# A change to a kernel

A Trainium2 kernel in raw Bass for eight cores. Each change is traced through the code before it is run; then its result is given, and at the end why.

## The inputs

From the reference program:

~~~python
kernel_name = 'mk_seq_postln_d1_jaxref_2048_d12554'
def setup_inputs(seed: int = 0):
    np.random.seed(seed)
    _w = jnp.asarray
    def _L0_attn_setup():
        import jax, jax.numpy as jnp
        import numpy as np
        B, S, H = (4, 2048, 2048)
        key = jax.random.key(seed)
        k1, k2, k3 = jax.random.split(key, 3)
        xav_qkv = float(np.sqrt(6.0 / (H + 3 * H)))
        xav_out = float(np.sqrt(6.0 / (H + H)))
        return {'hidden_states': jax.random.normal(k1, (B, S, H), dtype=jnp.float32), 'w_qkv': jax.random.uniform(k2, (3 * H, H), minval=-xav_qkv, maxval=xav_qkv, dtype=jnp.float32), 'b_qkv': jnp.zeros((3 * H,), dtype=jnp.float32), 'w_out': jax.random.uniform(k3, (H, H), minval=-xav_out, maxval=xav_out, dtype=jnp.float32), 'b_out': jnp.zeros((H,), dtype=jnp.float32)}
    _L0_attn_in = _L0_attn_setup()
    def _L0_ffn_setup():
        import jax, jax.numpy as jnp
        import numpy as np
        BLOCK = 64
        def dequant4bit(q, scale):
            return (q.astype(jnp.float32) - 7.5) * jnp.repeat(scale, BLOCK, axis=1)
        key = jax.random.key(seed)
        ks = jax.random.split(key, 11)
        B, S, D, H, R = (4, 2048, 2048, 8192, 16)
        return {'x1': jax.random.normal(ks[0], (B, S, D), jnp.float32), 'w_up_q': jax.random.randint(ks[1], (H, D), 0, 16, dtype=jnp.int32), 'w_up_scale': jax.random.uniform(ks[2], (H, D // BLOCK), jnp.float32) * 0.02, 'b_up': jax.random.normal(ks[3], (H,), jnp.float32) * 0.01, 'w_up_lora_a': jax.random.normal(ks[4], (D, R), jnp.float32) * 0.02, 'w_up_lora_b': jax.random.normal(ks[5], (R, H), jnp.float32) * 0.02, 'w_down_q': jax.random.randint(ks[6], (D, H), 0, 16, dtype=jnp.int32), 'w_down_scale': jax.random.uniform(ks[7], (D, H // BLOCK), jnp.float32) * 0.02, 'b_down': jax.random.normal(ks[8], (D,), jnp.float32) * 0.01, 'w_down_lora_a': jax.random.normal(ks[9], (H, R), jnp.float32) * 0.02, 'w_down_lora_b': jax.random.normal(ks[10], (R, D), jnp.float32) * 0.02}
    _L0_ffn_in = _L0_ffn_setup()
    _d = {
        "L0_attn_hidden_states": _L0_attn_in["hidden_states"],
        "L0_attn_w_qkv": _L0_attn_in["w_qkv"],
        "L0_attn_b_qkv": _L0_attn_in["b_qkv"],
        "L0_attn_w_out": _L0_attn_in["w_out"],
        "L0_attn_b_out": _L0_attn_in["b_out"],
        "L0_ffn_w_up_q": _L0_ffn_in["w_up_q"],
        "L0_ffn_w_up_scale": _L0_ffn_in["w_up_scale"],
        "L0_ffn_b_up": _L0_ffn_in["b_up"],
        "L0_ffn_w_up_lora_a": _L0_ffn_in["w_up_lora_a"],
        "L0_ffn_w_up_lora_b": _L0_ffn_in["w_up_lora_b"],
        "L0_ffn_w_down_q": _L0_ffn_in["w_down_q"],
        "L0_ffn_w_down_scale": _L0_ffn_in["w_down_scale"],
        "L0_ffn_b_down": _L0_ffn_in["b_down"],
        "L0_ffn_w_down_lora_a": _L0_ffn_in["w_down_lora_a"],
        "L0_ffn_w_down_lora_b": _L0_ffn_in["w_down_lora_b"],
    }
    _x0 = _d["L0_attn_hidden_states"]
    _d["L0_attn_hidden_states"] = jax.random.normal(jax.random.fold_in(jax.random.key(seed), 1), (4, 2048, 2048), dtype=_x0.dtype)
    del _x0
    return _d
~~~

## The kernel

This version passes the check below. Parts that the changes do not touch are left out, as marked.

~~~python
import contextlib
import numpy as np
import concourse.bass as bass
import concourse.mybir as mybir
from concourse.bass_utils import run_bass_kernel_spmd
F32 = mybir.dt.float32
BF16 = mybir.dt.bfloat16
I8 = mybir.dt.int8
AF = mybir.ActivationFunctionType
ALU = mybir.AluOpType
AX = mybir.AxisListType
EPS = 1e-5
D = 2048
T = 2048
TO = 1024
FF = 8192
R = 16
DC = D // 128
NCH = 40
RING = 7
NU = 64
NUNIT = 4 * NU
NW = 4
NQ = 3
NL = 16
LAST = NUNIT - NL
def unit_at(p):
    base = LAST - 3 * NL
    if p < base:
        return p
    g, r = divmod(p - base, 4)
    return base + 3 * g + r if r < 3 else LAST + g
PLACE = {unit_at(p): p for p in range(NUNIT)}
def build_program():
    nc = bass.Bass("TRN2", target_bir_lowering=False)
    RSQH = float(1.0 / np.sqrt(D))
    def din(name, shape, dtype=F32):
        return nc.dram_tensor(name, shape, dtype, kind="ExternalInput")
    xq = din("xq", [128, DC * TO])
    xo = din("xo", [128, DC * TO])
    xn = din("xn", [8, 128, 4096])
    xres = din("xres", [TO, D])
    wq0 = din("wq0", [128, DC * 512])
    wq1 = din("wq1", [6, 128, 4096])
    wk = din("wk", [8, 128, 4096])
    wv = din("wv", [8, 128, 4096])
    wo = din("wo", [8, 128, 4096])
    bq = din("bq", [128, DC])
    bk = din("bk", [128, DC])
    bv = din("bv", [128, DC])
    bo = din("bo", [D])
    ident = din("ident", [128, 128])
    upq = din("upq", [NU, 128, 2048], I8)
# ... lines 54 to 62 left out
    y = nc.dram_tensor("y", [TO, D], F32, kind="ExternalOutput")
    LIMIT = 212800
    ARENA = nc.bump_sbuf(LIMIT)[0]
    SIZE = {F32: 4, BF16: 2, I8: 1}
    top = [0]
    def sb(name, n, dtype, at=None):
        start = top[0] if at is None else at
        end = start + (n * SIZE[dtype] + 31) // 32 * 32
        if at is None:
            top[0] = end
        assert end <= LIMIT, f"{name} overflows sbuf ({end})"
        return nc.alloc_sbuf_tensor_at(name, [128, n], dtype, offset=ARENA + start)
    s_bq, s_bv = sb("s_bq", DC, F32), sb("s_bv", DC, F32)
# ... lines 76 to 98 left out
    KB = 1024
    R1 = top[0]
    R2, R3, R4 = R1 + 32 * KB, R1 + 64 * KB, R1 + 96 * KB
    CH = R1 + 128 * KB
    PW = CH + RING * 8 * KB
    s_xq = sb("s_xq", DC * TO, BF16, R1)
    s_xo = sb("s_xo", DC * TO, BF16, R2)
    s_qt = sb("s_qt", DC * TO, BF16, R3)
    s_qk = sb("s_qk", DC * TO, BF16, R4)
    s_pt = sb("s_pt", DC * TO, BF16, R3)
    s_px = sb("s_px", DC * TO, BF16, R4)
    s_ctx = sb("s_ctx", DC * TO, BF16, R1)
    s_ch = [sb(f"s_ch{i}", 4096, BF16, CH + i * 8 * KB) for i in range(RING)]
    s_p = [sb(f"s_p{i}", T, BF16, PW + i * 4 * KB) for i in range(2)]
    s_h = [sb(f"s_h{i}", D, F32, R2 + i * 8 * KB) for i in range(8)]
    s_bo = sb("s_bo", D, F32, PW)
# ... lines 115 to 120 left out
    s_w = [sb(f"s_w{i}", 2048, BF16, CH + 40 * KB + i * 4 * KB) for i in range(NW)]
    s_l = [sb(f"s_l{i}", 2048, BF16, (R4 if i < 8 else R2) + i % 8 * 4 * KB) for i in range(NL)]
    s_q = [sb(f"s_q{i}", 2048, I8, CH + i * 2 * KB) for i in range(NQ)]
    s_su = [sb(f"s_su{i}", 256, F32, CH + 6 * KB + i * KB) for i in range(2)]
    def cols(b, n):
        return b[:, :].rearrange("p (c o) -> p c o", o=n)
    xq_v, xo_v, qt_v, qk_v = (cols(b, TO) for b in (s_xq, s_xo, s_qt, s_qk))
    pt_v, px_v, ctx_v, xt_v = (cols(b, TO) for b in (s_pt, s_px, s_ctx, s_xt))
    ch512 = [cols(b, 512) for b in s_ch]
    ch256 = [cols(b, 256) for b in s_ch]
    wu_v = [cols(b, 128) for b in s_w]
    wd_v = [cols(b, 512) for b in s_w]
    ld_v = [cols(b, 512) for b in s_l]
    qu_v = [cols(b, 128) for b in s_q]
    qd_v = [cols(b, 512) for b in s_q]
    aup_v, adn_v = cols(s_aup, R), cols(s_adn, R)
    xq_d, xo_d = (t[:, :].rearrange("p (c t) -> p c t", t=TO) for t in (xq, xo))
    wq0_d = wq0[:, :].rearrange("p (c o) -> p c o", o=512)
    def x2(u):
        return (s_x2a if u < 32 else s_x2b)[:, (u % 32) * 512:(u % 32) * 512 + 512]
    with contextlib.ExitStack() as stack:
        en = stack.enter_context
        ps = en(nc.psum_tensor("ps", [128, 4096], F32))
        def bank(b):
            return ps[:, b * 512:(b + 1) * 512]
        def bank16(b):
            return ps[:, b * 512:(b + 1) * 512].bitcast(BF16).rearrange("p (c t) -> p c t", t=128)
        def S(name):
            return en(nc.semaphore(name))
        def SS(name, n):
            return [S(f"{name}{i}") for i in range(n)]
        d_c, d_cc, d_z = S("d_c"), S("d_cc"), S("d_z")
        d_x0, d_w0 = SS("d_x0_", 8), SS("d_w0_", 8)
        d_xo, d_ch, d_xr = S("d_xo"), SS("d_ch", RING), SS("d_xr", 8)
        d_bo, d_bd, d_sd = S("d_bo"), S("d_bd"), S("d_sd")
        d_q, d_su = SS("d_q", NQ), SS("d_su", 2)
        d_ya, d_yb = S("d_ya"), S("d_yb")
        pe_t0, pe_t1 = S("pe_t0"), S("pe_t1")
        pe_r, pe_s, pe_tr = S("pe_r"), S("pe_s"), S("pe_tr")
        pe_o, pe_x = S("pe_o"), S("pe_x")
        pe_l1, pe_l2, pe_u, pe_w, pe_d = S("pe_l1"), S("pe_l2"), S("pe_u"), S("pe_w"), S("pe_d")
        ac_t, ac_tr, ac_exp, ac_std, ac_x = S("ac_t"), S("ac_tr"), S("ac_exp"), S("ac_std"), S("ac_x")
        ac_xb, ac_h = S("ac_xb"), S("ac_h")
        ac_l1, ac_l2, ac_u, ac_y = S("ac_l1"), S("ac_l2"), S("ac_u"), S("ac_y")
        dv_i, dv_t, dv_r, dv_m4, dv_m, dv_mr, dv_nb = (S(n) for n in ("dv_i", "dv_t", "dv_r", "dv_m4", "dv_m", "dv_mr", "dv_nb"))
        dv_rs, dv_n, dv_tr, dv_h, dv_bn, dv_mv, dv_rstd = (S(n) for n in ("dv_rs", "dv_n", "dv_tr", "dv_h", "dv_bn", "dv_mv", "dv_rstd"))
        dv_x, dv_q, dv_d, dv_nmr, dv_y = (S(n) for n in ("dv_x", "dv_q", "dv_d", "dv_nmr", "dv_y"))
        po_b, po_d = S("po_b"), S("po_d")
        def pair(g):
            return g % 4 if g < 32 else (1, 0, 3, 2)[g % 4]
        def key_blocks(qt):
            return (0, 1, 2, 3) if qt < 2 else (2, 3, 0, 1)
        def up_bank(hf, u):
            return (4 * ((u // 4) % 2) + u % 4 + 4 * hf) % 8
        def dn_bank(hf, db, t):
            return (4 * ((db + 1) % 2) + t + 4 * hf) % 8
        def prog_pool(g):
            def chunk(k):
                if k >= RING:
                    if k - RING < 32:
                        g.wait_ge(pe_t1, max(4, 2 * (k - RING) + 2))
                    else:
                        g.wait_ge(pe_o, 8 * ((k - RING - 32) // 2 + 1))
                src = wq1[k - 2] if k < 8 else (wk, xn, wv, wo)[k // 8 - 1][k % 8]
                g.dma_start(s_ch[k % RING][:, :], src).then_inc(d_ch[k % RING], 16)
            for i in range(8):
                g.dma_start(xq_v[:, 2 * i:2 * i + 2, :], xq_d[:, 2 * i:2 * i + 2, :]).then_inc(d_x0[i], 16)
                g.dma_start(ch512[i // 4][:, 2 * (i % 4):2 * (i % 4) + 2, :], wq0_d[:, 2 * i:2 * i + 2, :]).then_inc(d_w0[i], 16)
            chunk(2)
            chunk(3)
            g.dma_start(s_id[:, :], ident[:, :]).then_inc(d_cc, 16)
            g.dma_start(s_bk[:, :], bk[:, :]).then_inc(d_cc, 16)
            g.dma_start(s_aup[:, :], aup[:, :]).then_inc(d_cc, 16)
            g.dma_start(s_adn[:, :], adn[:, :]).then_inc(d_cc, 16)
            for k in range(4, 7):
                chunk(k)
            g.wait_ge(dv_i, 3)
            for j in range(4):
                g.dma_start(s_bupl[32 * j:32 * j + R, :], bupl[j]).then_inc(d_z, 16)
                g.dma_start(s_bdnl[32 * j:32 * j + R, :], bdnl[:, :]).then_inc(d_z, 16)
            for k in range(7, 15):
                chunk(k)
                for c in (2 * (k - 7), 2 * (k - 7) + 1):
                    g.dma_start(xo_v[:, c, :], xo_d[:, c, :]).then_inc(d_xo, 16)
            for k in range(15, 27):
                chunk(k)
            for t in range(8):
                if t == 4:
                    for k in range(27, 34):
                        chunk(k)
                g.wait_ge(d_xr[t], 16)
                g.wait_ge(d_bo, 16)
                g.tensor_tensor(s_h[t][:, :], s_h[t][:, :], s_bo[:, :], ALU.add).then_inc(po_b, 1)
            for k in range(34, NCH):
                chunk(k)
            g.wait_ge(d_bd, 16)
            for t in range(8):
                g.wait_ge(ac_h, t + 1)
                g.tensor_tensor(s_h[t][:, :], s_h[t][:, :], s_bdn[:, :], ALU.add).then_inc(po_d, 1)
        def prog_sync(s):
            s.dma_start(s_bq[:, :], bq[:, :]).then_inc(d_c, 16)
            s.dma_start(s_bv[:, :], bv[:, :]).then_inc(d_c, 16)
            s.dma_start(s_bup[:, :], bup[:, :]).then_inc(d_c, 16)
            s.wait_ge(pe_s, 32)
# ... lines 225 to 227 left out
            s.dma_start(s_bo[:, :], bo[:].partition_broadcast(128)).then_inc(d_bo, 16)
            s.wait_ge(pe_t0, 48)
            s.wait_ge(pe_t1, 48)
            for t in range(4, 8):
                s.dma_start(s_h[t][:, :], xres[t * 128:(t + 1) * 128, :]).then_inc(d_xr[t], 16)
# ... lines 233 to 235 left out
            for p in range(NUNIT):
# ... lines 237 to 243 left out
                if p >= NQ:
                    s.wait_ge(dv_q, p - NQ + 1)
                s.dma_start(s_q[p % NQ][:, :], upq[i] if i < NU else dnq[i - NU]).then_inc(d_q[p % NQ], 16)
                if p == 48:
                    s.wait_ge(po_d, 8)
# ... lines 249 to 253 left out
            s.wait_ge(d_yb, 16 * 8)
        def prog_pe(t):
            def chunk_ready(k):
                t.wait_ge(d_ch[k % RING], 16 * ((k - 2) // RING + 1 if k % RING < 2 else k // RING + 1))
            def mm(b, w, x, first, last):
                return t.matmul(bank(b), w, x, start=first, stop=last)
            for c in range(DC):
                if c % 2 == 0:
                    t.wait_ge(d_x0[c // 2], 16)
                    t.wait_ge(d_w0[c // 2], 16)
                for o in range(4):
                    for qb in range(2):
                        m = mm(2 * o + qb, ch512[c // 8][:, c % 8, o * 128:(o + 1) * 128],
                               xq_v[:, c, qb * 512:qb * 512 + 512], c == 0, c == DC - 1)
                        if c == DC - 1:
                            m.then_inc(pe_t1 if qb else pe_t0, 1)
            def tile(G, k, half, source, ready=None):
                b = 2 * pair(G)
                chunk_ready(k)
                t.wait_ge(ac_t, G - 3)
                t.wait_ge(dv_t, G - 3)
                for c in range(DC):
                    if ready is not None:
                        t.wait_ge(ac_t, ready + c + 1)
                        t.wait_ge(dv_t, ready + c + 1)
                    for qb in range(2):
                        m = mm(b + qb, ch256[k % RING][:, c, half * 128:half * 128 + 128],
                               source[:, c, qb * 512:qb * 512 + 512], c == 0, c == DC - 1)
                        if c == DC - 1:
                            m.then_inc(pe_t1 if qb else pe_t0, 1)
            for G in range(4, 16):
                tile(G, G // 2, G % 2, xq_v)
            for G in range(16, 32):
                tile(G, G // 2, G % 2, qt_v, 0 if G == 16 else None)
            t.wait_ge(ac_t, 31)
            t.wait_ge(d_cc, 16 * 4)
            for qt in range(8):
                for c in range(DC):
                    m = t.matmul(ps[:, 4 * 512 + qt:4 * 512 + qt + 1], qt_v[:, c, qt * 128:(qt + 1) * 128],
                                 s_bk[:, c:c + 1], start=(c == 0), stop=(c == DC - 1))
            m.then_inc(pe_r, 1)
            def transposes(qt):
                t.wait_ge(dv_n, qt + 1)
                for hb in range(2):
                    for i in range(8):
                        kc = 8 * hb + i
                        m = t.transpose(bank16(4 * (qt % 2) + hb)[:, i, :], s_p[qt % 2][:, kc * 128:(kc + 1) * 128], s_id[:, :])
                    m.then_inc(pe_tr, 1)
            t.wait_ge(d_xo, 16 * DC)
            for qt in range(8):
                if qt == 0:
                    t.wait_ge(ac_t, 32)
                    t.wait_ge(dv_t, 32)
                elif qt == 1:
                    t.wait_ge(dv_r, 1)
                else:
                    t.wait_ge(ac_exp, qt - 1)
                for i, kb in enumerate(key_blocks(qt)):
                    if qt >= 2 and i == 2:
                        t.wait_ge(ac_tr, qt - 1)
                        t.wait_ge(dv_tr, qt - 1)
                    for c in range(DC):
# ... lines 316 to 318 left out
                if qt:
                    transposes(qt - 1)
            def px(G, qb):
                k = G // 2
                chunk_ready(k)
                t.wait_ge(ac_tr, 4 * qb + 4)
                t.wait_ge(dv_tr, 4 * qb + 4)
                for c in range(DC):
                    m = mm(2 * pair(G) + qb, ch256[k % RING][:, c, (G % 2) * 128:(G % 2) * 128 + 128],
                           pt_v[:, c, qb * 512:qb * 512 + 512], c == 0, c == DC - 1)
                m.then_inc(pe_t1 if qb else pe_t0, 1)
            t.wait_ge(ac_exp, 7)
            px(32, 0)
            t.wait_ge(ac_tr, 7)
            t.wait_ge(dv_tr, 7)
            px(33, 0)
            transposes(7)
            px(32, 1)
            px(33, 1)
            t.wait_ge(ac_exp, 8)
            t.wait_ge(ac_tr, 8)
            t.wait_ge(dv_tr, 8)
            for G in range(34, 48):
# ... lines 342 to 344 left out
            def norm_transposes(i):
                t.wait_ge(ac_xb, i + 1)
                if i >= 2:
                    t.wait_ge(ac_x, i - 1)
                    t.wait_ge(dv_x, i - 1)
                for hb in range(2):
                    for j in range(8):
                        c = 8 * hb + j
                        m = t.transpose(bank16(4 + 2 * (i % 2) + hb)[:, j, :], s_xb[i % 2][:, c * 128:(c + 1) * 128], s_id[:, :])
                    m.then_inc(pe_x, 1)
            for sl in range(4):
                for i in range(8):
                    h = 8 * sl + i
                    if h < 2:
                        t.wait_ge(dv_t if h else ac_t, 62)
                    elif h == 4:
                        t.wait_ge(dv_t, 64)
                    if h >= 4:
                        t.wait_ge(dv_h, h - 3)
                    for c in range(DC):
                        if i == 0 and c % 8 == 0:
                            chunk_ready(32 + 2 * sl + c // 8)
                        if h == 0:
                            t.wait_ge(ac_t, 48 + c + 1)
                        m = mm(h % 4, ctx_v[:, c, i * 128:(i + 1) * 128], ch512[(32 + 2 * sl + c // 8) % RING][:, c % 8, :],
                               c == 0, c == DC - 1)
                    m.then_inc(pe_o, 1)
                    if sl == 3 and i >= 2:
                        norm_transposes(i - 2)
            t.wait_ge(d_z, 16 * 8)
            for hf in range(2):
                h0 = hf * 512
                t.wait_ge(ac_x, 4 * (hf + 1))
                t.wait_ge(dv_x, 4 * (hf + 1))
                t.wait_ge(dv_h, 32)
# ... lines 380 to 385 left out
                for u in range(NU):
# ... lines 387 to 390 left out
                    if u == 4:
                        if hf:
                            t.wait_ge(dv_d, 16)
                        else:
                            t.wait_ge(ac_x, 8)
                            t.wait_ge(dv_x, 8)
                    if u >= 8:
# ... lines 398 to 431 left out
            for i in range(4):
                for u in range(NU):
                    if i == 0 and u % 4 == 0:
                        t.wait_ge(dv_q, PLACE[LAST + u // 4] + 1)
                    mm(dn_bank(1, 3, i), x2(u)[:, i * 128:(i + 1) * 128], ld_v[u // 4][:, u % 4, :], u == 0, False)
                mm(dn_bank(1, 3, i), s_t2[:, i * 128:(i + 1) * 128], s_bdnl[:, 3 * 512:4 * 512], False, True).then_inc(pe_d, 1)
        def prog_act(a):
            def std(i):
                a.wait_ge(dv_mv, i + 1)
                a.activation(s_std[:, i:i + 1], s_mv[:, 2 * i + 1:2 * i + 2], AF.Sqrt, bias=s_eps[:, 0:1]).then_inc(ac_std, 1)
            def normed(i):
                a.wait_ge(dv_nmr, i + 1)
                if i >= 2:
                    a.wait_ge(pe_x, 2 * (i - 1))
                a.activation(s_xb[i % 2][:, :], s_h[i][:, :], AF.Identity, scale=s_rstd[:, i:i + 1],
                             bias=s_nmr[:, i:i + 1]).then_inc(ac_xb, 1)
            def norm_transposed(i):
                a.wait_ge(pe_x, 2 * i + 1)
                a.activation(xt_v[:, 0:8, i * 128:(i + 1) * 128], bank16(4 + 2 * (i % 2)), AF.Copy).then_inc(ac_x, 1)
            def residual(i):
                a.activation(s_h[i][:, :], s_h[i][:, :], AF.Identity, scale=s_rstd[:, i:i + 1],
                             bias=s_nmr[:, i:i + 1]).then_inc(ac_h, 1)
            def store(i, c0, done):
                a.wait_ge(dv_nmr, 9 + i)
                a.activation(s_h[i][:, c0:D], s_h[i][:, c0:D], AF.Identity, scale=s_rstd[:, 8 + i:9 + i],
                             bias=s_nmr[:, 8 + i:9 + i]).then_inc(ac_y, 1)
                a.wait_ge(ac_y, i + 1)
                a.dma_start(y[i * 128:(i + 1) * 128, c0:D], s_h[i][:, c0:D]).then_inc(done, 16)
            a.wait_ge(d_c, 16 * 3)
            a.wait_ge(dv_i, 3)
            for G in range(32):
                a.wait_ge(pe_t0, G + 1)
                if G < 16:
                    a.activation(qt_v[:, G, 0:512], bank(2 * pair(G)), AF.Identity, bias=s_bq[:, G:G + 1]).then_inc(ac_t, 1)
                else:
                    a.activation(qk_v[:, G - 16, 0:512], bank(2 * pair(G)), AF.Copy).then_inc(ac_t, 1)
            def transposed(qt):
                a.wait_ge(pe_tr, 2 * qt + 1)
                a.activation(pt_v[:, 0:8, qt * 128:(qt + 1) * 128], bank16(4 * (qt % 2)), AF.Copy).then_inc(ac_tr, 1)
            for qt in range(8):
                a.wait_ge(dv_nb, qt + 1)
                if qt >= 2:
                    a.wait_ge(pe_tr, 2 * (qt - 1))
                b = 4 * (qt % 2) * 512
                a.activation(s_p[qt % 2][:, :], ps[:, b:b + 2048], AF.Exp, bias=s_nb[:, qt:qt + 1], scale=RSQH,
                             accum_out=s_sum[:, qt:qt + 1]).then_inc(ac_exp, 1)
                if qt:
                    transposed(qt - 1)
            a.wait_ge(pe_t0, 33)
            a.activation(px_v[:, 0, 0:512], bank(2 * pair(32)), AF.Copy).then_inc(ac_t, 1)
            a.wait_ge(pe_t0, 34)
            a.activation(px_v[:, 1, 0:512], bank(2 * pair(33)), AF.Copy).then_inc(ac_t, 1)
            transposed(7)
            for G in range(34, 64):
                a.wait_ge(pe_t0, G + 1)
                if G < 48:
                    a.activation(px_v[:, G - 32, 0:512], bank(2 * pair(G)), AF.Copy).then_inc(ac_t, 1)
                else:
                    a.activation(ctx_v[:, G - 48, 0:512], bank(2 * pair(G)), AF.Identity, bias=s_bv[:, G - 48:G - 47]).then_inc(ac_t, 1)
            for i in range(8):
                std(i)
                normed(i)
                if i >= 2:
                    norm_transposed(i - 2)
            for hf in range(2):
                b1, b2 = (3 + 4 * hf) % 8, 4 * hf
                a.wait_ge(pe_l1, hf + 1)
                for j in range(4):
                    a.activation(s_t1[32 * j:32 * j + R, :], bank(b1)[0:R, :], AF.Copy).then_inc(ac_l1, 1)
                if hf == 0:
                    norm_transposed(6)
                    norm_transposed(7)
                for u in range(NU):
                    a.wait_ge(pe_u, hf * NU + u + 1)
                    a.activation(x2(u), bank(up_bank(hf, u)), AF.Relu, bias=s_bup[:, u:u + 1]).then_inc(ac_u, 1)
                    if hf == 0 and u % 4 == 3 and 3 < u < 36:
                        residual(u // 4 - 1)
# ... lines 509 to 515 left out
                for j in range(4):
                    a.activation(s_t2[32 * j:32 * j + R, :], bank(b2)[32 * j:32 * j + R, :], AF.Copy).then_inc(ac_l2, 1)
            for i in range(4, 8):
                std(8 + i)
                store(i, 1024, d_yb)
        def prog_dve(v):
            def transposed(qt):
                v.wait_ge(pe_tr, 2 * qt + 2)
                v.tensor_copy(pt_v[:, 8:16, qt * 128:(qt + 1) * 128], bank16(4 * (qt % 2) + 1)).then_inc(dv_tr, 1)
# ... lines 525 to 546 left out
            def stats(k, i, blk):
                v.bn_stats(s_bn[:, (i * 4 + blk) * 6:(i * 4 + blk) * 6 + 6], s_h[i][:, blk * 512:(blk + 1) * 512]).then_inc(dv_bn, 1)
            def moments(k, i):
                v.bn_aggr(s_mv[:, 2 * k:2 * k + 2], s_bn[:, i * 24:(i + 1) * 24]).then_inc(dv_mv, 1)
            def rstd(k):
                v.wait_ge(ac_std, k + 1)
                v.reciprocal(s_rstd[:, k:k + 1], s_std[:, k:k + 1]).then_inc(dv_rstd, 1)
            def offset(k):
                v.wait_ge(dv_rstd, k + 1)
                v.tensor_scalar(s_nmr[:, k:k + 1], s_mv[:, 2 * k:2 * k + 1], s_rstd[:, k:k + 1], -1.0,
                                ALU.mult, ALU.mult).then_inc(dv_nmr, 1)
            def norm_transposed(i):
                v.wait_ge(pe_x, 2 * i + 2)
                v.tensor_copy(xt_v[:, 8:16, i * 128:(i + 1) * 128], bank16(5 + 2 * (i % 2))).then_inc(dv_x, 1)
            def second(i, c1):
                rstd(8 + i)
                offset(8 + i)
                if c1:
                    v.tensor_scalar(s_h[i][:, 0:c1], s_h[i][:, 0:c1], s_mv[:, 16 + 2 * i:17 + 2 * i], s_rstd[:, 8 + i:9 + i],
                                    ALU.subtract, ALU.mult).then_inc(dv_y, 1)
            v.memset(s_eps[:, :], EPS).then_inc(dv_i, 1)
            v.memset(s_bdnl[:, :], 0.0).then_inc(dv_i, 1)
            v.memset(s_t2[:, :], 0.0).then_inc(dv_i, 1)
            v.wait_ge(d_c, 16 * 3)
            for G in range(32):
                v.wait_ge(pe_t1, G + 1)
                if G < 16:
                    v.tensor_scalar(qt_v[:, G, 512:1024], bank(2 * pair(G) + 1), s_bq[:, G:G + 1], None, ALU.add).then_inc(dv_t, 1)
                else:
                    v.tensor_copy(qk_v[:, G - 16, 512:1024], bank(2 * pair(G) + 1)).then_inc(dv_t, 1)
            v.wait_ge(pe_r, 1)
            v.tensor_copy(s_r[:, :], ps[:, 2048:2056]).then_inc(dv_r, 1)
            for qt in range(8):
                b = 4 * (qt % 2)
                for i, kb in enumerate(key_blocks(qt)):
                    v.wait_ge(pe_s, 4 * qt + i + 1)
                    v.reduce_max(s_m4[:, 4 * qt + i:4 * qt + i + 1], bank(b + kb), AX.X).then_inc(dv_m4, 1)
                v.wait_ge(dv_m4, 4 * qt + 4)
                v.reduce_max(s_m[:, qt:qt + 1], s_m4[:, 4 * qt:4 * qt + 4], AX.X).then_inc(dv_m, 1)
                v.wait_ge(dv_r, 1)
                v.wait_ge(dv_m, qt + 1)
                v.tensor_tensor(s_mr[:, qt:qt + 1], s_m[:, qt:qt + 1], s_r[:, qt:qt + 1], ALU.add).then_inc(dv_mr, 1)
                v.wait_ge(dv_mr, qt + 1)
                v.tensor_scalar(s_nb[:, qt:qt + 1], s_r[:, qt:qt + 1], s_mr[:, qt:qt + 1], RSQH,
                                ALU.subtract, ALU.mult).then_inc(dv_nb, 1)
                if qt:
                    transposed(qt - 1)
                v.wait_ge(ac_exp, qt + 1)
                v.reciprocal(s_rs[:, qt:qt + 1], s_sum[:, qt:qt + 1]).then_inc(dv_rs, 1)
                v.wait_ge(dv_rs, qt + 1)
                v.tensor_scalar(s_p[qt % 2][:, :], s_p[qt % 2][:, :], s_rs[:, qt:qt + 1], None, ALU.mult).then_inc(dv_n, 1)
            transposed(7)
            for G in range(32, 64):
                v.wait_ge(pe_t1, G + 1)
                if G < 48:
                    v.tensor_copy(px_v[:, G - 32, 512:1024], bank(2 * pair(G) + 1)).then_inc(dv_t, 1)
                else:
                    v.tensor_scalar(ctx_v[:, G - 48, 512:1024], bank(2 * pair(G) + 1), s_bv[:, G - 48:G - 47], None,
                                    ALU.add).then_inc(dv_t, 1)
            for sl in range(4):
                for i in range(8):
                    h = 8 * sl + i
                    v.wait_ge(pe_o, h + 1)
                    if sl == 0:
                        v.wait_ge(po_b, i + 1)
                    hb = s_h[i][:, sl * 512:(sl + 1) * 512]
                    v.tensor_tensor(hb, bank(h % 4), hb, ALU.add).then_inc(dv_h, 1)
                    v.wait_ge(dv_h, h + 1)
                    stats(h, i, sl)
# ... lines 616 to 624 left out
            def block_end(hf, db, j):
                i, k = 4 * hf + j, hf * 16 + db * 4 + j
                v.wait_ge(pe_d, k + 1)
                v.wait_ge(po_d, i + 1)
                hb = s_h[i][:, db * 512:(db + 1) * 512]
                v.tensor_tensor(hb, bank(dn_bank(hf, db, j)), hb, ALU.add).then_inc(dv_d, 1)
                v.wait_ge(dv_d, k + 1)
                stats(32 + k, i, db)
                if db == 3:
                    v.wait_ge(dv_bn, 32 + k + 1)
                    moments(8 + i, i)
# ... lines 636 to 659 left out
def column_order():
    return np.arange(D).reshape(128, DC).T.reshape(-1)
def lay_out_shared(w_qkv, b_qkv, w_out, b_out, w_up_q, w_up_scale, b_up, a_up, b_upl, w_dn_q, w_dn_scale, b_dn, a_dn, b_dnl):
    f32 = np.float32
    j = column_order()
    def arr(a):
        return np.asarray(a, dtype=f32)
    def flat(a, *shape):
        return np.ascontiguousarray(a).reshape(shape)
    def chunks(w):
        return flat(w.reshape(16, 128, 8, 256).transpose(2, 1, 0, 3), 8, 128, 4096)
    w_qkv, b_qkv = arr(w_qkv), arr(b_qkv)
    wqT = w_qkv[:D].T
    return {
        "wq0": flat(wqT[:, :512].reshape(16, 128, 512).transpose(1, 0, 2), 128, 8192),
        "wq1": np.ascontiguousarray(chunks(wqT)[2:]),
        "wk": chunks(w_qkv[D:2 * D]),
        "wv": chunks(w_qkv[2 * D:].T),
        "wo": flat(arr(w_out)[j].T.reshape(2, 8, 128, 4, 512).transpose(3, 0, 2, 1, 4), 8, 128, 4096),
        "bq": flat(b_qkv[:D].reshape(16, 128).T, 128, 16),
        "bk": flat(b_qkv[D:2 * D].reshape(16, 128).T, 128, 16),
        "bv": flat(b_qkv[2 * D:].reshape(16, 128).T, 128, 16),
        "bo": flat(arr(b_out)[j], D),
        "ident": np.eye(128, dtype=f32),
        "upq": flat(np.asarray(w_up_q).astype(np.int8).reshape(128, 64, 128, 16).transpose(1, 2, 3, 0), 64, 128, 2048),
# ... lines 685 to 689 left out
        "dns": flat(arr(w_dn_scale)[j].T, 128, D),
        "adn": flat(arr(a_dn), 128, 1024),
        "bdnl": flat(arr(b_dnl)[:, j], 16, D),
        "bdn": flat(arr(b_dn)[j], D),
    }
def lay_out_tokens(x, half):
    own, other = x[half * TO:(half + 1) * TO], x[(1 - half) * TO:(2 - half) * TO]
    def transposed(a):
        return np.ascontiguousarray(a.T.reshape(16, 128, TO).transpose(1, 0, 2)).reshape(128, 16 * TO)
    both = np.concatenate([own, other], axis=0)
    return {
        "xq": transposed(own),
        "xo": transposed(other),
        "xn": np.ascontiguousarray(both.reshape(16, 128, 8, 256).transpose(2, 1, 0, 3)).reshape(8, 128, 4096),
        "xres": np.ascontiguousarray(own[:, column_order()]),
    }
def kernel(L0_attn_hidden_states, L0_attn_w_qkv, L0_attn_b_qkv, L0_attn_w_out,
# ... lines 707 to 725 left out
~~~

## The check

Each version is built for the chip and then run in the instruction-level simulator with its race detector on. The run must end, and the outputs must be finite and agree with the reference within bounds. A version can fail by a data race, a semaphore race, a deadlock, NaN or inf, wrong values, a read of memory that it has not written, or a refusal by the build. The simulator fills memory that was never written with NaN and refuses most reads of bytes that still belong to an earlier tile.

## Change 1, to the kernel above

~~~diff
--- before.py
+++ after.py
@@ -36,11 +36,11 @@
     RSQH = float(1.0 / np.sqrt(D))
     def din(name, shape, dtype=F32):
         return nc.dram_tensor(name, shape, dtype, kind="ExternalInput")
-    xq = din("xq", [128, DC * TO])
-    xo = din("xo", [128, DC * TO])
+    xq = din("xq", [DC, 128, TO])
+    xo = din("xo", [DC, 128, TO])
     xn = din("xn", [8, 128, 4096])
     xres = din("xres", [TO, D])
-    wq0 = din("wq0", [128, DC * 512])
+    wq0 = din("wq0", [DC, 128, 512])
     wq1 = din("wq1", [6, 128, 4096])
     wk = din("wk", [8, 128, 4096])
     wv = din("wv", [8, 128, 4096])
@@ -105,6 +105,7 @@
     s_xo = sb("s_xo", DC * TO, BF16, R2)
     s_qt = sb("s_qt", DC * TO, BF16, R3)
     s_qk = sb("s_qk", DC * TO, BF16, R4)
+    s_qa = sb("s_qa", 8 * TO, F32, R4)
     s_pt = sb("s_pt", DC * TO, BF16, R3)
     s_px = sb("s_px", DC * TO, BF16, R4)
     s_ctx = sb("s_ctx", DC * TO, BF16, R1)
@@ -126,6 +127,7 @@
         return b[:, :].rearrange("p (c o) -> p c o", o=n)
     xq_v, xo_v, qt_v, qk_v = (cols(b, TO) for b in (s_xq, s_xo, s_qt, s_qk))
     pt_v, px_v, ctx_v, xt_v = (cols(b, TO) for b in (s_pt, s_px, s_ctx, s_xt))
+    qa_v = cols(s_qa, TO)
     ch512 = [cols(b, 512) for b in s_ch]
     ch256 = [cols(b, 256) for b in s_ch]
     wu_v = [cols(b, 128) for b in s_w]
@@ -134,8 +136,6 @@
     qu_v = [cols(b, 128) for b in s_q]
     qd_v = [cols(b, 512) for b in s_q]
     aup_v, adn_v = cols(s_aup, R), cols(s_adn, R)
-    xq_d, xo_d = (t[:, :].rearrange("p (c t) -> p c t", t=TO) for t in (xq, xo))
-    wq0_d = wq0[:, :].rearrange("p (c o) -> p c o", o=512)
     def x2(u):
         return (s_x2a if u < 32 else s_x2b)[:, (u % 32) * 512:(u % 32) * 512 + 512]
     with contextlib.ExitStack() as stack:
@@ -150,19 +150,22 @@
         def SS(name, n):
             return [S(f"{name}{i}") for i in range(n)]
         d_c, d_cc, d_z = S("d_c"), S("d_cc"), S("d_z")
-        d_x0, d_w0 = SS("d_x0_", 8), SS("d_w0_", 8)
+        d_x0, d_w0 = SS("d_x0_", DC), SS("d_w0_", DC)
+        d_wa = SS("d_wa", 2)
         d_xo, d_ch, d_xr = S("d_xo"), SS("d_ch", RING), SS("d_xr", 8)
         d_bo, d_bd, d_sd = S("d_bo"), S("d_bd"), S("d_sd")
         d_q, d_su = SS("d_q", NQ), SS("d_su", 2)
         d_ya, d_yb = S("d_ya"), S("d_yb")
         pe_t0, pe_t1 = S("pe_t0"), S("pe_t1")
+        pe_a0, pe_a1 = S("pe_a0"), S("pe_a1")
         pe_r, pe_s, pe_tr = S("pe_r"), S("pe_s"), S("pe_tr")
         pe_o, pe_x = S("pe_o"), S("pe_x")
         pe_l1, pe_l2, pe_u, pe_w, pe_d = S("pe_l1"), S("pe_l2"), S("pe_u"), S("pe_w"), S("pe_d")
-        ac_t, ac_tr, ac_exp, ac_std, ac_x = S("ac_t"), S("ac_tr"), S("ac_exp"), S("ac_std"), S("ac_x")
+        ev_t0, ev_t1, ev_a0, ev_a1 = S("ev_t0"), S("ev_t1"), S("ev_a0"), S("ev_a1")
+        ac_tr, ac_exp, ac_std, ac_x = S("ac_tr"), S("ac_exp"), S("ac_std"), S("ac_x")
         ac_xb, ac_h = S("ac_xb"), S("ac_h")
         ac_l1, ac_l2, ac_u, ac_y = S("ac_l1"), S("ac_l2"), S("ac_u"), S("ac_y")
-        dv_i, dv_t, dv_r, dv_m4, dv_m, dv_mr, dv_nb = (S(n) for n in ("dv_i", "dv_t", "dv_r", "dv_m4", "dv_m", "dv_mr", "dv_nb"))
+        dv_i, dv_r, dv_m4, dv_m, dv_mr, dv_nb = (S(n) for n in ("dv_i", "dv_r", "dv_m4", "dv_m", "dv_mr", "dv_nb"))
         dv_rs, dv_n, dv_tr, dv_h, dv_bn, dv_mv, dv_rstd = (S(n) for n in ("dv_rs", "dv_n", "dv_tr", "dv_h", "dv_bn", "dv_mv", "dv_rstd"))
         dv_x, dv_q, dv_d, dv_nmr, dv_y = (S(n) for n in ("dv_x", "dv_q", "dv_d", "dv_nmr", "dv_y"))
         po_b, po_d = S("po_b"), S("po_d")
@@ -183,17 +186,18 @@
                         g.wait_ge(pe_o, 8 * ((k - RING - 32) // 2 + 1))
                 src = wq1[k - 2] if k < 8 else (wk, xn, wv, wo)[k // 8 - 1][k % 8]
                 g.dma_start(s_ch[k % RING][:, :], src).then_inc(d_ch[k % RING], 16)
-            for i in range(8):
-                g.dma_start(xq_v[:, 2 * i:2 * i + 2, :], xq_d[:, 2 * i:2 * i + 2, :]).then_inc(d_x0[i], 16)
-                g.dma_start(ch512[i // 4][:, 2 * (i % 4):2 * (i % 4) + 2, :], wq0_d[:, 2 * i:2 * i + 2, :]).then_inc(d_w0[i], 16)
-            chunk(2)
-            chunk(3)
+            for hc in range(2):
+                for c in range(8 * hc, 8 * hc + 8):
+                    g.dma_start(xq_v[:, c, :], xq[c]).then_inc(d_x0[c], 16)
+                    g.dma_start(ch512[c // 8][:, c % 8, :], wq0[c]).then_inc(d_w0[c], 16)
+                for k in (2, 3):
+                    g.dma_start(s_ch[k][:, 2048 * hc:2048 * hc + 2048], wq1[k - 2][:, 2048 * hc:2048 * hc + 2048]).then_inc(d_ch[k] if hc else d_wa[k - 2], 16)
+            for k in range(4, 7):
+                chunk(k)
             g.dma_start(s_id[:, :], ident[:, :]).then_inc(d_cc, 16)
             g.dma_start(s_bk[:, :], bk[:, :]).then_inc(d_cc, 16)
             g.dma_start(s_aup[:, :], aup[:, :]).then_inc(d_cc, 16)
             g.dma_start(s_adn[:, :], adn[:, :]).then_inc(d_cc, 16)
-            for k in range(4, 7):
-                chunk(k)
             g.wait_ge(dv_i, 3)
             for j in range(4):
                 g.dma_start(s_bupl[32 * j:32 * j + R, :], bupl[j]).then_inc(d_z, 16)
@@ -201,7 +205,7 @@
             for k in range(7, 15):
                 chunk(k)
                 for c in (2 * (k - 7), 2 * (k - 7) + 1):
-                    g.dma_start(xo_v[:, c, :], xo_d[:, c, :]).then_inc(d_xo, 16)
+                    g.dma_start(xo_v[:, c, :], xo[c]).then_inc(d_xo, 16)
             for k in range(15, 27):
                 chunk(k)
             for t in range(8):
@@ -257,35 +261,56 @@
                 t.wait_ge(d_ch[k % RING], 16 * ((k - 2) // RING + 1 if k % RING < 2 else k // RING + 1))
             def mm(b, w, x, first, last):
                 return t.matmul(bank(b), w, x, start=first, stop=last)
-            for c in range(DC):
-                if c % 2 == 0:
-                    t.wait_ge(d_x0[c // 2], 16)
-                    t.wait_ge(d_w0[c // 2], 16)
-                for o in range(4):
-                    for qb in range(2):
-                        m = mm(2 * o + qb, ch512[c // 8][:, c % 8, o * 128:(o + 1) * 128],
-                               xq_v[:, c, qb * 512:qb * 512 + 512], c == 0, c == DC - 1)
-                        if c == DC - 1:
-                            m.then_inc(pe_t1 if qb else pe_t0, 1)
+            for hc in range(2):
+                done0, done1 = (pe_t0, pe_t1) if hc else (pe_a0, pe_a1)
+                last = 8 * hc + 7
+                for c in range(8 * hc, 8 * hc + 8):
+                    t.wait_ge(d_x0[c], 16)
+                    t.wait_ge(d_w0[c], 16)
+                    for o in range(4):
+                        if hc and c == 8:
+                            t.wait_ge(ev_a0, 5 + o)
+                            t.wait_ge(ev_a1, 5 + o)
+                        for qb in range(2):
+                            m = mm(2 * o + qb, ch512[c // 8][:, c % 8, o * 128:(o + 1) * 128],
+                                   xq_v[:, c, qb * 512:qb * 512 + 512], c % 8 == 0, c == last)
+                            if c == last:
+                                m.then_inc(done1 if qb else done0, 1)
+                for G in range(4, 8):
+                    k = G // 2
+                    if hc:
+                        chunk_ready(k)
+                        t.wait_ge(ev_t0, G - 3)
+                        t.wait_ge(ev_t1, G - 3)
+                    else:
+                        t.wait_ge(d_wa[k - 2], 16)
+                        t.wait_ge(ev_a0, G - 3)
+                        t.wait_ge(ev_a1, G - 3)
+                    for c in range(8 * hc, 8 * hc + 8):
+                        for qb in range(2):
+                            m = mm(2 * pair(G) + qb, ch256[k][:, c, (G % 2) * 128:(G % 2) * 128 + 128],
+                                   xq_v[:, c, qb * 512:qb * 512 + 512], c % 8 == 0, c == last)
+                            if c == last:
+                                m.then_inc(done1 if qb else done0, 1)
             def tile(G, k, half, source, ready=None):
                 b = 2 * pair(G)
                 chunk_ready(k)
-                t.wait_ge(ac_t, G - 3)
-                t.wait_ge(dv_t, G - 3)
+                t.wait_ge(ev_t0, G - 3)
+                t.wait_ge(ev_t1, G - 3)
                 for c in range(DC):
                     if ready is not None:
-                        t.wait_ge(ac_t, ready + c + 1)
-                        t.wait_ge(dv_t, ready + c + 1)
+                        t.wait_ge(ev_t0, ready + c + 1)
+                        t.wait_ge(ev_t1, ready + c + 1)
                     for qb in range(2):
                         m = mm(b + qb, ch256[k % RING][:, c, half * 128:half * 128 + 128],
                                source[:, c, qb * 512:qb * 512 + 512], c == 0, c == DC - 1)
                         if c == DC - 1:
                             m.then_inc(pe_t1 if qb else pe_t0, 1)
-            for G in range(4, 16):
+            for G in range(8, 16):
                 tile(G, G // 2, G % 2, xq_v)
             for G in range(16, 32):
                 tile(G, G // 2, G % 2, qt_v, 0 if G == 16 else None)
-            t.wait_ge(ac_t, 31)
+            t.wait_ge(ev_t0, 31)
             t.wait_ge(d_cc, 16 * 4)
             for qt in range(8):
                 for c in range(DC):
@@ -302,8 +327,8 @@
             t.wait_ge(d_xo, 16 * DC)
             for qt in range(8):
                 if qt == 0:
-                    t.wait_ge(ac_t, 32)
-                    t.wait_ge(dv_t, 32)
+                    t.wait_ge(ev_t0, 32)
+                    t.wait_ge(ev_t1, 32)
                 elif qt == 1:
                     t.wait_ge(dv_r, 1)
                 else:
@@ -356,16 +381,16 @@
                 for i in range(8):
                     h = 8 * sl + i
                     if h < 2:
-                        t.wait_ge(dv_t if h else ac_t, 62)
+                        t.wait_ge(ev_t1 if h else ev_t0, 62)
                     elif h == 4:
-                        t.wait_ge(dv_t, 64)
+                        t.wait_ge(ev_t1, 64)
                     if h >= 4:
                         t.wait_ge(dv_h, h - 3)
                     for c in range(DC):
                         if i == 0 and c % 8 == 0:
                             chunk_ready(32 + 2 * sl + c // 8)
                         if h == 0:
-                            t.wait_ge(ac_t, 48 + c + 1)
+                            t.wait_ge(ev_t0, 48 + c + 1)
                         m = mm(h % 4, ctx_v[:, c, i * 128:(i + 1) * 128], ch512[(32 + 2 * sl + c // 8) % RING][:, c % 8, :],
                                c == 0, c == DC - 1)
                     m.then_inc(pe_o, 1)
@@ -459,12 +484,15 @@
                 a.dma_start(y[i * 128:(i + 1) * 128, c0:D], s_h[i][:, c0:D]).then_inc(done, 16)
             a.wait_ge(d_c, 16 * 3)
             a.wait_ge(dv_i, 3)
-            for G in range(32):
+            for G in range(8):
+                a.wait_ge(pe_a0, G + 1)
+                a.activation(qa_v[:, G, 0:512], bank(2 * pair(G)), AF.Identity, bias=s_bq[:, G:G + 1]).then_inc(ev_a0, 1)
+            for G in range(8, 32):
                 a.wait_ge(pe_t0, G + 1)
                 if G < 16:
-                    a.activation(qt_v[:, G, 0:512], bank(2 * pair(G)), AF.Identity, bias=s_bq[:, G:G + 1]).then_inc(ac_t, 1)
+                    a.activation(qt_v[:, G, 0:512], bank(2 * pair(G)), AF.Identity, bias=s_bq[:, G:G + 1]).then_inc(ev_t0, 1)
                 else:
-                    a.activation(qk_v[:, G - 16, 0:512], bank(2 * pair(G)), AF.Copy).then_inc(ac_t, 1)
+                    a.activation(qk_v[:, G - 16, 0:512], bank(2 * pair(G)), AF.Copy).then_inc(ev_t0, 1)
             def transposed(qt):
                 a.wait_ge(pe_tr, 2 * qt + 1)
                 a.activation(pt_v[:, 0:8, qt * 128:(qt + 1) * 128], bank16(4 * (qt % 2)), AF.Copy).then_inc(ac_tr, 1)
@@ -478,16 +506,16 @@
                 if qt:
                     transposed(qt - 1)
             a.wait_ge(pe_t0, 33)
-            a.activation(px_v[:, 0, 0:512], bank(2 * pair(32)), AF.Copy).then_inc(ac_t, 1)
+            a.activation(px_v[:, 0, 0:512], bank(2 * pair(32)), AF.Copy).then_inc(ev_t0, 1)
             a.wait_ge(pe_t0, 34)
-            a.activation(px_v[:, 1, 0:512], bank(2 * pair(33)), AF.Copy).then_inc(ac_t, 1)
+            a.activation(px_v[:, 1, 0:512], bank(2 * pair(33)), AF.Copy).then_inc(ev_t0, 1)
             transposed(7)
             for G in range(34, 64):
                 a.wait_ge(pe_t0, G + 1)
                 if G < 48:
-                    a.activation(px_v[:, G - 32, 0:512], bank(2 * pair(G)), AF.Copy).then_inc(ac_t, 1)
+                    a.activation(px_v[:, G - 32, 0:512], bank(2 * pair(G)), AF.Copy).then_inc(ev_t0, 1)
                 else:
-                    a.activation(ctx_v[:, G - 48, 0:512], bank(2 * pair(G)), AF.Identity, bias=s_bv[:, G - 48:G - 47]).then_inc(ac_t, 1)
+                    a.activation(ctx_v[:, G - 48, 0:512], bank(2 * pair(G)), AF.Identity, bias=s_bv[:, G - 48:G - 47]).then_inc(ev_t0, 1)
             for i in range(8):
                 std(i)
                 normed(i)
@@ -568,12 +596,22 @@
             v.memset(s_bdnl[:, :], 0.0).then_inc(dv_i, 1)
             v.memset(s_t2[:, :], 0.0).then_inc(dv_i, 1)
             v.wait_ge(d_c, 16 * 3)
-            for G in range(32):
+            for G in range(8):
+                v.wait_ge(pe_a1, G + 1)
+                v.tensor_scalar(qa_v[:, G, 512:1024], bank(2 * pair(G) + 1), s_bq[:, G:G + 1], None, ALU.add).then_inc(ev_a1, 1)
+            for G in range(8):
+                v.wait_ge(pe_t0, G + 1)
+                v.wait_ge(ev_a0, G + 1)
+                v.tensor_tensor(qt_v[:, G, 0:512], bank(2 * pair(G)), qa_v[:, G, 0:512], ALU.add).then_inc(ev_t0, 1)
+                v.wait_ge(pe_t1, G + 1)
+                v.wait_ge(ev_a1, G + 1)
+                v.tensor_tensor(qt_v[:, G, 512:1024], bank(2 * pair(G) + 1), qa_v[:, G, 512:1024], ALU.add).then_inc(ev_t1, 1)
+            for G in range(8, 32):
                 v.wait_ge(pe_t1, G + 1)
                 if G < 16:
-                    v.tensor_scalar(qt_v[:, G, 512:1024], bank(2 * pair(G) + 1), s_bq[:, G:G + 1], None, ALU.add).then_inc(dv_t, 1)
+                    v.tensor_scalar(qt_v[:, G, 512:1024], bank(2 * pair(G) + 1), s_bq[:, G:G + 1], None, ALU.add).then_inc(ev_t1, 1)
                 else:
-                    v.tensor_copy(qk_v[:, G - 16, 512:1024], bank(2 * pair(G) + 1)).then_inc(dv_t, 1)
+                    v.tensor_copy(qk_v[:, G - 16, 512:1024], bank(2 * pair(G) + 1)).then_inc(ev_t1, 1)
             v.wait_ge(pe_r, 1)
             v.tensor_copy(s_r[:, :], ps[:, 2048:2056]).then_inc(dv_r, 1)
             for qt in range(8):
@@ -599,10 +637,10 @@
             for G in range(32, 64):
                 v.wait_ge(pe_t1, G + 1)
                 if G < 48:
-                    v.tensor_copy(px_v[:, G - 32, 512:1024], bank(2 * pair(G) + 1)).then_inc(dv_t, 1)
+                    v.tensor_copy(px_v[:, G - 32, 512:1024], bank(2 * pair(G) + 1)).then_inc(ev_t1, 1)
                 else:
                     v.tensor_scalar(ctx_v[:, G - 48, 512:1024], bank(2 * pair(G) + 1), s_bv[:, G - 48:G - 47], None,
-                                    ALU.add).then_inc(dv_t, 1)
+                                    ALU.add).then_inc(ev_t1, 1)
             for sl in range(4):
                 for i in range(8):
                     h = 8 * sl + i
@@ -671,7 +709,7 @@
     w_qkv, b_qkv = arr(w_qkv), arr(b_qkv)
     wqT = w_qkv[:D].T
     return {
-        "wq0": flat(wqT[:, :512].reshape(16, 128, 512).transpose(1, 0, 2), 128, 8192),
+        "wq0": flat(wqT[:, :512], 16, 128, 512),
         "wq1": np.ascontiguousarray(chunks(wqT)[2:]),
         "wk": chunks(w_qkv[D:2 * D]),
         "wv": chunks(w_qkv[2 * D:].T),
@@ -695,7 +733,7 @@
 def lay_out_tokens(x, half):
     own, other = x[half * TO:(half + 1) * TO], x[(1 - half) * TO:(2 - half) * TO]
     def transposed(a):
-        return np.ascontiguousarray(a.T.reshape(16, 128, TO).transpose(1, 0, 2)).reshape(128, 16 * TO)
+        return np.ascontiguousarray(a.T).reshape(16, 128, TO)
     both = np.concatenate([own, other], axis=0)
     return {
         "xq": transposed(own),
~~~

### Trace

1. The diff, in order.
 - `xq`, `xo`, `wq0` become 3-D DRAM tensors; their rearranged views go, and `lay_out_shared`/`lay_out_tokens` change the host layout.
 - `s_qa`, 8*TO F32 at R4, is new, with view `qa_v`. It shares bytes with `s_qk`.
 - Semaphores: `d_x0`, `d_w0` grow to 16 each; `d_wa` (2), `pe_a0`, `pe_a1`, `ev_a0`, `ev_a1` are new; `ac_t` becomes `ev_t0`, `dv_t` becomes `ev_t1`.
 - Pool: the first loads go in two halves, slots 2 and 3 by column halves; chunks 4 to 6 precede the constants; `xo[c]` is indexed directly.
 - PE: groups G=0..7 run as two contraction halves over c=0..7 and c=8..15; `tile` starts at G=8; wait names change.
 - ACT: the first eight evacuations write `qa_v` on `ev_a0`; the rest increment `ev_t0`.
 - DVE: the first eight write `qa_v` on `ev_a1`; a new loop adds the second PSUM half to `qa_v` and increments both `ev_t0` and `ev_t1`.

2. Layouts. `a.T` is (2048, 1024), so `reshape(16, 128, TO)` puts feature 128c+p at [c, p], the same element that the old [p, c] view gave. `wqT[:, :512]` reshaped to 16, 128, 512 does the same for the weights. `xq[c]` is [128, 1024] against `xq_v[:, c, :]` of [128, 1024], and `wq0[c]` is [128, 512] against `ch512[c // 8][:, c % 8, :]`. The casting DMAs stay on the Pool queue, where the Trainium skill's DMA page puts casts. Shapes and values agree.

3. Slots 2 and 3. Does the half `2048 * hc` match what PE reads? `ch256[k][:, c, ...]` starts at column 256c, so c=0..7 covers columns 0..2047 and c=8..15 covers 2048..4095. The first half increments `d_wa[k - 2]`, and PE does `t.wait_ge(d_wa[k - 2], 16)`. The second half increments `d_ch[k]` to 16, and `chunk_ready(2)` asks 16*(2//7+1)=16. Chunk 9, next in slot 2, waits `pe_t1 >= 6`, so both halves of G=4,5 have been consumed; chunk 7 waits `pe_t1 >= 4`, after the second-half G=0..3. The refills are ordered.

4. Space and aliasing of `s_qa`. Its size is 8*1024*4 = 32768 bytes, exactly R4's 32 KB, so no growth. First write: ACT after `pe_a0 >= 1`; nothing printed earlier uses R4. Could a `qk_v` write overtake a `qa_v` read? ACT's first `qk_v` write waits `pe_t0 >= 17`, from tile 16, which waits `ev_t1 >= 13`. Only DVE increments `ev_t1`, and the 13th comes after its whole add loop. That closes the reuse.

5. PSUM reuse in the halves. First half G=0..3 fills pairs 0..3; G=4 waits `ev_a0 >= 1` and `ev_a1 >= 1`, through G=7 with 4. Second half G=0 takes pair 0, last held by first-half G=4, and waits `ev_a0 >= 5 + o`, so 5 for o=0 and 8 for o=3, likewise `ev_a1`. Second-half G=4 waits `ev_t0 >= 1` and `ev_t1 >= 1`, G=7 waits 4. Each half starts with `c % 8 == 0` at a bank whose previous group is evacuated, and stops at `last`. No bank is shared at once.

6. Deadlock? DVE drains eight first halves on `pe_a1`, which PE supplies before the second half; it then waits `pe_t0 >= G+1`, `ev_a0 >= G+1`. ACT delivers eight `ev_a0` with no dependence on the add loop. PE's second-half G=4 needs DVE's add of G=0, which needs `pe_t0 >= 1` and `pe_t1 >= 1`, already issued, and the first-half copies. ACT at G=8 waits `pe_t0 >= 9`, which needs tile 8 and so `ev_t0 >= 5`. The chain moves forward.

7. Operands of the add. `v.tensor_tensor(qt_v[:, G, 0:512], bank(2 * pair(G)), qa_v[:, G, 0:512], ALU.add)` has one PSUM input and one SBUF input, within the Trainium skill's PSUM page limit of one PSUM tensor input for VectorE. The `qa_v` halves are waited on by `ev_a0` and `ev_a1` before reading. Bias enters once, in the first half. The output is 512 wide.

8. Semaphore `ev_t0`, now raised by two engines. DVE raises it in `for G in range(8)`, eight times; ACT raises it from `for G in range(8, 32)`. Does something make the eight DVE increments precede ACT's first? ACT's first waits only `a.wait_ge(pe_t0, 9)`. The ninth `pe_t0` comes from tile 8, and tile 8 waits `ev_t0 >= 5` and `ev_t1 >= 5`. That proves DVE has finished the adds of G=0..4, nothing about G=5,6,7. The adds of G=5..7 need only `pe_t0`/`pe_t1` up to 8 and the first-half copies.

9. Middle trip by hand. Suppose DVE has finished G=4: `ev_t0` = 5, `ev_t1` = 5. PE runs tile 8 on pair 0, ACT evacuates it and raises `ev_t0`. Meanwhile DVE's add of G=5 raises it too, with no edge between the two. PE at tile 9 does `t.wait_ge(ev_t0, 6)`, meaning the G=5 add; it can be met by ACT's G=8 increment instead. Tiles 10 and 11 ask 7 and 8 with the same ambiguity, while ACT's G=8, 9, 10 increments may stand among DVE's.

10. Does the following `ev_t1` wait rescue the data? `t.wait_ge(ev_t1, 6)` is raised only by DVE, after that engine's `ev_t0` add for G=5, and the Trainium skill calls VectorE's queue strict FIFO. So PE does not overwrite pair 1 early, and values stay right. The `ev_t0 >= 6` wait itself stands first and still has two possible sources on unordered engines. The protection of memory does not order the increments.

11. Later waits. Tile 12 asks `ev_t0 >= 9`; by program order it follows `ev_t1 >= 8` at tile 11, so all eight DVE increments are in and the ninth is ACT's. Tile 16 with `ready` climbs to 16, all 8+8. The values 31, 32, 62 and `48 + c + 1` come from ACT alone after that. `ev_t1` has one raising engine throughout, and `ev_a0`, `ev_a1` one each. The ambiguity is confined to tiles 9 to 11.

12. Weighing. Layout, space, bank reuse, aliasing and progress hold on the printed lines; the lines left out of `prog_act` and `prog_dve` lie in later phases. What remains is `ev_t0`: ACT's G=8 increment and DVE's G=5..7 increments are unordered, and PE's `wait_ge(ev_t0, G - 3)` at G=9 can be met by either. Data are shielded by the `ev_t1` wait, so a data race or wrong values is not expected; the detector is expected to report a semaphore race.

Verdict before the run: it fails with a semaphore race (chance of passing: 8 in 100).

### Result

The version failed with a semaphore race.

~~~text
SemaphoreRace: Activation (I-11494) increments semaphore 177:ev_t0 from 8 to 9 and is not ordered after PE (I-1329)'s wait for it >= 6, which can be met by DVE (I-9735) (incremented it to 6) and also by this update: on hardware the wait may pass after either.
~~~

## Trying a fix

Steps 8 and 9 found this fault: `PE (I-1329)` is tile 9's wait for `ev_t0 >= 6`, `DVE (I-9735)` is the add for G=5, and `Activation (I-11494)` is the G=8 evacuation, raising 8 to 9. With `ev_t0` shared and PE's waits as they stand, that first Activation increment is to follow all eight DVE increments.

~~~diff
--- before.py
+++ after.py
@@ -488,4 +488,5 @@
                 a.wait_ge(pe_a0, G + 1)
                 a.activation(qa_v[:, G, 0:512], bank(2 * pair(G)), AF.Identity, bias=s_bq[:, G:G + 1]).then_inc(ev_a0, 1)
+            a.wait_ge(ev_t0, 8)
             for G in range(8, 32):
                 a.wait_ge(pe_t0, G + 1)
~~~

Activation raises `ev_t0` only after DVE's eight increments, so every PE wait up to 8 counts DVE alone, and later ones count a fixed order. No deadlock is expected: all eight `ev_a0` increments precede the new wait, and PE's second half needs `ev_t0` only up to 4. No space is added. `ev_t1` has one raising engine. A second fault hidden by the first is the remaining risk, and a small one. Chance of passing: 93 in 100.

The patched version passed the check.

The run confirms that ordering Activation's `ev_t0` increments after DVE's eight clears the report, and the check reported no other fault; the patched version was not run on a chip. The patch cures the fault. It gives up the overlap of ACT's G=8 evacuation with DVE's adds of G=5..7. While `ev_t0` is shared and PE waits for 8 of it ahead of its `ev_t1` wait, Activation's first increment has to come after all eight DVE increments; a place after PE's wait for 8 would give that order too. A separate semaphore for the adds would remove the need.

## Why change 1 failed

The rule is the checker's, from the message: an increment that a `>=` wait did not count but that can also meet it has to be ordered after that wait, or after the increments that the wait counted. Before the change `ac_t` was raised by ACT alone and `dv_t` by DVE alone, so each count grew in one engine's order.

By the code, a chip's data look unharmed, for the reason in step 10. Not run on a chip.

The trace in hindsight. The forecast of a semaphore race was right. Steps 8 and 9 decided it, and step 10's shield by `ev_t1` holds in the code. Step 11's counts hold: 8 from DVE plus 8 from ACT give 16 after G=15, and tile 16's `ready` reaches 16. The result settles the doubt of steps 8 and 9; the patched version's passing leaves layout, aliasing and progress without a reported fault.

To carry over. When a second engine starts raising a semaphore that one engine raised before, check for each wait that every increment it does not count is ordered after it or after the increments it counts: here tile 8 proved five DVE adds, and ACT's first update could pass the other three.
